# A change to a kernel

A Trainium2 kernel in raw Bass. Each change is traced through the code before it is run; then its result is given, and at the end why.

## The inputs

From the reference program:

~~~python
kernel_name = 'mk_gnn_preln_d4_gnn_r32_2cb539'
~~~

The reference program's inputs, by name, type and shape:

~~~text
x: float32 [3125, 128]
src: int32 [50000]
dst: int32 [50000]
edge_weight: float32 [50000]
L0_gnn_weight: float32 [128, 128]
L0_gnn_bias: float32 [128]
L1_gnn_Wl: float32 [128, 128]
L1_gnn_bl: float32 [128]
L1_gnn_Wr: float32 [128, 128]
L1_gnn_br: float32 [128]
L2_gnn_gat_W0: float32 [8, 128, 16]
L2_gnn_gat_a0_src: float32 [8, 16]
L2_gnn_gat_a0_dst: float32 [8, 16]
L2_gnn_gat_W1: float32 [8, 128, 128]
L2_gnn_gat_a1_src: float32 [8, 128]
L2_gnn_gat_a1_dst: float32 [8, 128]
L2_gnn_gcn_W0: float32 [128, 128]
L2_gnn_gcn_W1: float32 [128, 128]
L3_gnn_t: float32 [10, 128]
L3_gnn_init_weight: float32 [1, 128, 128]
L3_gnn_root_weight: float32 [1, 1, 128, 128]
L3_gnn_bias: float32 [1, 1, 1, 128]
~~~

## The kernel

This version passes the check below. Parts that the changes do not touch are left out, as marked.

~~~python
from contextlib import ExitStack
import concourse.bass as bass
from concourse import mybir
F32, BF16 = mybir.dt.float32, mybir.dt.bfloat16
F32R = mybir.dt.float32r
I32, U32, I16 = mybir.dt.int32, mybir.dt.uint32, mybir.dt.int16
ALU = mybir.AluOpType
ACT = mybir.ActivationFunctionType
AX_X = mybir.AxisListType.X
AX_XY = mybir.AxisListType.XY
P = 128
D = 128
N = 3125
NB = -(-N // P)
NP = NB * P
E = 50000
NC = 392
# ... lines 18 to 20 left out
NBATCH = NC // BC
# ... lines 22 to 26 left out
SMALL, LARGE = 2.0 ** -110, 2.0 ** 110
# ... lines 28 to 32 left out
        self.sem, self.n = sem, 0
    def do(self, instruction):
        self.n += 1
        instruction.then_inc(self.sem, 1)
        return self.n
# ... lines 38 to 41 left out
        self.sem, self.base = sem, base
    def at(self, n):
        return self.base + n
class Signal:
    def __init__(self, sem):
        self.sem, self.end = sem, 0
# ... lines 48 to 50 left out
class Windows:
    def __init__(self, e, table, tag, most=N):
        self.e, self.table, self.tag, self.most, self.regs, self.v = e, table, tag, most, [], []
    def load(self, c0):
        self.free()
        e = self.e
        self.c0 = c0
        self.regs = [e.alloc_register(f"{self.tag}_{c0}_{k}") for k in range(BC)]
        e.reg_load(self.regs, self.table[0:1, c0:c0 + BC])
        self.v = [e.snap(r, donate=True, min_val=0, max_val=self.most) for r in self.regs]
# ... lines 61 to 68 left out
    def of(self, ap, c):
# ... lines 70 to 74 left out
    def __init__(self, at, word, end=WORDS):
        self.at, self.word, self.end = at, word, end
# ... lines 77 to 79 left out
    def get(self, shape, dt=F32, parts=P):
        n = 1
        for s in shape:
            n *= s
        v = self.at(self.word, shape, dt, parts)
        self.word += n if dt in (F32, I32, U32) else -(-n // 2)
        assert self.word <= self.end, "the arena is full"
        return v
# ... lines 88 to 91 left out
def build(nc, a, out):
    ctx = ExitStack()
    with ctx:
        sem = lambda name: ctx.enter_context(nc.semaphore(name))
        arena_at = -(-nc.sbuf_base // 64) * 64
        arena = ctx.enter_context(nc.sbuf_tensor("arena", [P, WORDS], F32))
        banks = ctx.enter_context(nc.psum_tensor("banks", [P, 8, 512], F32))
        ctx.enter_context(nc.allow_non_contiguous_dma(reason="columns of single words, in small numbers"))
        def at(word, shape, dt=F32, parts=P):
            n = 1
            for s in shape:
                n *= s
            w = n if dt in (F32, I32, U32) else -(-n // 2)
            assert word + w <= WORDS, (word, w)
            v = arena[0:parts, word:word + w]
            if dt != F32:
                v = v.bitcast(dt)
            if len(shape) == 2:
                v = v.rearrange("p (a b) -> p a b", b=shape[1])
            if len(shape) == 3:
                v = v.rearrange("p (a b c) -> p a b c", b=shape[1], c=shape[2])
            return v
# ... lines 114 to 118 left out
        x_rows = dram("x_rows", [NP, D])
# ... lines 120 to 131 left out
        ident = wide[:, P:2 * P]
        identb = keep.get([P], BF16)
# ... lines 134 to 150 left out
        ACC0 = at(keep_end, [NP])
# ... lines 152 to 177 left out
        NG = len(groups())
# ... lines 179 to 192 left out
        class FirstNorm:
# ... lines 194 to 200 left out
            def load(self, e):
                f, h = N // P, N // P // 2
                rows = lambda b0, b1: a["x"][b0 * P:b1 * P, :].rearrange("(b p) f -> p b f", p=P)
                e.dma_start(self.X[:, 0:h, :], rows(0, h)).then_inc(self.x_in.sem, 16)
                e.dma_start(self.X[:, h:f, :], rows(h, f)).then_inc(self.x_in.sem, 16)
                e.dma_start(self.X[0:N - f * P, f, :], a["x"][f * P:N, :]).then_inc(self.x_in.sem, 16)
            def variances(self, e):
# ... lines 208 to 215 left out
                e.tensor_scalar_add(self.rs, self.mv[:, :, 1], 1e-5).then_inc(self.var.sem, 1)
            def scales(self, e):
# ... lines 218 to 220 left out
                e.scalar_tensor_tensor(self.shift, self.mv[:, :, 0], -1.0, self.rs, ALU.mult, ALU.mult).then_inc(self.rooted.sem, 1)
            def rows(self, e):
                e.wait_ge(self.var.sem, self.var.at(1))
                e.activation(self.rs, self.rs, ACT.Sqrt).then_inc(self.std.sem, 1)
# ... lines 225 to 229 left out
            def store(self, e):
                for g, (b0, n) in enumerate(groups()):
                    e.wait_ge(self.made.sem, self.made.at(g + 1))
                    e.dma_start(blocks(h_table)[:, b0:b0 + n, :], self.X[:, b0:b0 + n, :]).then_inc(norm_stored, 16)
        def block_end(b):
            return NC if b == NB - 1 else (b + 1) * P // 8 + 6
        def setup():
# ... lines 237 to 239 left out
            s0 = Space(at, scratch.word)
# ... lines 241 to 268 left out
            def load(e, k, z):
                v = {"s": a["src"], "d": a["dst"], "w": a["edge_weight"]}[k]
                e.dma_start(raw[k][:, 0:T - 1, :], v[0:(T - 1) * P * P].rearrange("(t p e) -> p t e", p=P, e=P)).then_inc(z, 16)
                e.dma_start(raw[k][0:nf, T - 1, :], v[(T - 1) * P * P:full * P].rearrange("(p e) -> p e", e=P)).then_inc(z, 16)
                e.dma_start(raw[k][nf:nf + 1, T - 1, 0:E - full * P], v[full * P:E].rearrange("(p e) -> p e", p=1)).then_inc(z, 16)
# ... lines 274 to 291 left out
            def pe(e):
# ... lines 293 to 295 left out
                for j, (v, o, t, n) in enumerate(turns):
                    if j >= 4:
                        e.wait_ge(table_copied, j - 3)
                    e.transpose(banks[:, j % 4, 0:n], v[0:n, t, :], ident[0:n, 0:n]).then_inc(turned_edges, 1)
# ... lines 300 to 305 left out
            def dve(e):
# ... lines 307 to 325 left out
                e.tensor_scalar(rf[:, T - 1, :], df[:, T - 1, :], df[:, T - 1, 0:1], None, ALU.subtract).then_inc(rel_made, 1)
# ... lines 327 to 375 left out
        def layer_norm_dve(e, ln, X, Y, space):
            var, std = ln
            stats, mv, rs = space.get([NB, 6]), space.get([NB, 2]), space.get([NB])
# ... lines 379 to 385 left out
            e.tensor_scalar_add(rs, mv[:, :, 1], 1e-5).then_inc(var.sem, 1)
# ... lines 387 to 393 left out
        def layer_norm_act(e, ln, space):
            var, std = ln
            space.get([NB, 8])
            rs = space.get([NB])
            e.wait_ge(var.sem, var.at(1))
            e.activation(rs, rs, ACT.Sqrt).then_inc(std.sem, 1)
        def load_x(e, X, landed):
            f = N // P
            e.dma_start(X[:, 0:f, :], a["x"][0:f * P, :].rearrange("(b p) f -> p b f", p=P)).then_inc(landed, 16)
            e.dma_start(X[0:N - f * P, f, :], a["x"][f * P:N, :]).then_inc(landed, 16)
# ... lines 404 to 407 left out
        l0_kept, l0_shared, l0_counted, l0_acc = sem("l0_kept"), sem("l0_shared"), sem("l0_counted"), sem("l0_acc")
        l1_x_in, l1_x_stored, l1_h_stored = ([sem(f"l1_{v}{k}") for k in range(2)] for v in ("x_in", "x_stored", "h_stored"))
        l1_h_made, l1_split, l1_turned = sem("l1_h_made"), sem("l1_split"), sem("l1_turned")
        l1_product, l1_evicted, l1_added, l1_diagonal, l1_degrees = (sem(f"l1_{v}") for v in ("product", "evicted", "added", "diagonal", "degrees"))
# ... lines 412 to 415 left out
        PACKS = [(sum(SIZES[:k]), n) for k, n in enumerate(SIZES)]
# ... lines 417 to 419 left out
        QUADS = [(b, min(QUAD, NB - b)) for b in range(0, NB, QUAD)]
        NQ = len(QUADS)
# ... lines 422 to 430 left out
        def rounded_from(name, word, columns):
            skip = word % 8
            return rounded(name, word - skip, columns + skip)[:, skip:]
# ... lines 434 to 436 left out
        TURN = 27
# ... lines 438 to 446 left out
            return CF.rearrange("p (b w) -> p b w", w=ROWW)[:, b0:b0 + n, 0:P]
        def counts_of(b, d0, n=1):
            return C[:, b, d0 * P:(d0 + n) * P]
# ... lines 450 to 456 stand in the diff
                self.pack, self.quad, self.b = pack, quad, b
                b0, n = PACKS[pack]
                self.first, self.last = b == b0, b == b0 + n - 1
                self.sum = pack * NQ + quad
        UNITS = [Unit(k, q, b) for k, (b0, n) in enumerate(PACKS) for q in range(NQ) for b in range(b0, b0 + n)]
        APART = 2
# ... lines 463 to 469 stand in the diff
            s2 = Space(at, L0_at)
            R, RX, RBANK = L0_RING, 4, 4
            W1 = WIN + 1
            CC = NB * W1
# ... lines 474 to 479 left out
            columns = s2.get([CC + 1], I16)
            LO, KEY = s2.get([NC]), s2.get([NC])
            STEP = s2.aligned([NC], I32)
            X, Hh = ([s2.get([D]) for _ in range(2)] for _ in range(2))
            W0, B0 = s2.get([D]), s2.get([D])
            stats, mv, rs = ([s2.get([n]) for _ in range(2)] for n in (6, 2, 1))
            temp = Space(at, keep_end)
# ... lines 487 to 502 stand in the diff
                e.wait_ge(norm_stored, 16 * NG)
                e.iota(columns, [[1, CC + 1]], base=0, channel_multiplier=0).then_inc(l0_room, 1)
                for c in range(NC):
                    if c >= R:
                        e.wait_ge(l0_summed, c - R + 1)
                    gather(e, G[:, c % R, :], h_table, SRC[:, c:c + 1]).then_inc(gathered[c % R], 16)
# ... lines 509 to 515 stand in the diff
                load(0)
                load(1)
                by_block = lambda v: v.rearrange("p (b w) -> p b w", b=NB)
                def save(b0, b1, z):
# ... lines 520 to 524 left out
                def rows_back(b0, b1, z):
                    e.dma_start(early.Xs[:, b0:b1, :], blocks(x_rows)[:, b0:b1, :]).then_inc(z, 16)
                    e.dma_start(early.Hs[:, b0:b1, :], blocks(h_rows)[:, b0:b1, :]).then_inc(z, 16)
                saved = 0
# ... lines 529 to 538 stand in the diff
                        e.wait_ge(l0_counted, block_end(1))
                        save(0, 2, adj_first)
                        e.wait_ge(loops_made, 1)
# ... lines 542 to 544 left out
                    while saved < MOST and UNITS[units_until[saved] - 1].slot + 2 < n.slot + 12:
                        save_pack(saved)
                        saved += 1
                        if saved == MOST:
                            e.wait_ge(adj_first, 32)
                            e.wait_ge(adj_most, 16 * MOST)
                            early.load(e)
                            for k2 in range(2):
                                stored = 16 * len(range(k2, b + 1, 2))
                                e.wait_ge(l1_x_stored[k2], stored)
                                e.wait_ge(l1_h_stored[k2], stored)
                            rows_back(0, early.MOST_ROWS, early.rows_in[0].sem)
                            assert early.MOST_ROWS <= b + 1
                assert saved == MOST
                rows_stored(e)
                rows_back(early.MOST_ROWS, NB, early.rows_in[1].sem)
                for k in range(MOST, len(PACKS)):
                    save_pack(k)
            def dve(e):
# ... lines 564 to 576 left out
                do(e.tensor_tensor(STEP[:, 0:NC - 1], FI[:, 1:NC], FI[:, 0:NC - 1], ALU.subtract))
                settle()
                e.memset(ACC0[:, N + 1:NP], 0.0).then_inc(l0_keys, 1)
                e.wait_ge(l0_room, 1)
                ready = {}
                def marks(g):
# ... lines 583 to 585 left out
                    ready["S"] = do(e.tensor_tensor(S[:, g % 2, :, 0:WIN], iota_w.unsqueeze(1).broadcast_to([P, BC, WIN]),
                                                    REL[:, c0:c0 + BC].unsqueeze(2).broadcast_to([P, BC, WIN]), ALU.is_equal))
                def weigh(g):
                    c0 = g * BC
                    e.wait_ge(own, ready["S"])
                    e.tensor_tensor(S[:, g % 2, :, 0:WIN], S[:, g % 2, :, 0:WIN],
                                    WT[:, c0:c0 + BC].unsqueeze(2).broadcast_to([P, BC, WIN]), ALU.mult).then_inc(l0_spread, 1)
# ... lines 593 to 606 stand in the diff
                def variance(n):
                    e.wait_ge(own, ready[n.b])
                    e.tensor_scalar_add(rs[n.k], mv[n.k][:, 1:2], 1e-5).then_inc(early.var.sem, 1)
                def inverse(n):
                    e.wait_ge(early.std.sem, early.std.at(n.b + 1))
                    ready[n.b] = do(e.reciprocal(rs[n.k], rs[n.k]))
                def normal(n):
                    e.wait_ge(own, ready[n.b])
# ... lines 615 to 621 stand in the diff
                def high(n):
                    e.wait_ge(l1_h_made, n.b + 1)
                    ready[n.b] = do(e.tensor_copy(part_of(n.b, 0), Hh[n.k]))
                def low(n):
                    e.wait_ge(own, ready[n.b])
                    if n.b >= LOWS:
                        e.wait_ge(l1_product, units_until[pack_of[n.b - LOWS]])
                    e.tensor_tensor(part_of(n.b, 1), Hh[n.k], part_of(n.b, 0), ALU.subtract).then_inc(l1_split, 1)
                def added(i):
                    u = UNITS[i]
                    total = banks[:, 4 + u.sum % 2, 0:QUADS[u.quad][1] * P].rearrange("p (b f) -> p b f", f=P)
                    e.wait_ge(l1_product, i + 1)
                    if u.pack == 0:
                        if u.quad == 0:
                            e.wait_ge(adj_first, 16)
                        e.tensor_copy(agg_quad(u.quad), total).then_inc(l1_added, 1)
                    else:
                        e.wait_ge(l1_added, u.sum - NQ + 1)
                        e.tensor_tensor(agg_quad(u.quad), agg_quad(u.quad), total, ALU.add).then_inc(l1_added, 1)
# ... lines 641 to 646 left out
                def first_loops():
                    e.wait_ge(l0_counted, block_end(1))
                    for b in range(2):
                        x = e.scalar_tensor_tensor(LOOPS[:, b, :], identb, SMALL, counts_of(b, b), ALU.mult, ALU.add)
                    x.then_inc(loops_made, 1)
                def last_degrees(lo, hi):
                    e.wait_ge(l0_counted, NC)
                    if lo == 0:
                        e.wait_ge(own, ready["degrees"])
                    do(e.tensor_reduce(part_degrees[:, lo:hi], C[:, lo:hi, NCOUNTED * P:], AX_X, ALU.add))
                def degrees(n, lo, hi):
                    e.wait_ge(l0_counted, block_end(n.b))
                    if "degrees" in ready:
                        e.wait_ge(own, ready["degrees"])
                    into = part_degrees if n.b else odeg1
                    ready["degrees", n.b] = do(e.tensor_reduce(into[:, lo:hi], C[:, lo:hi, n.b * P:(n.b + 1) * P], AX_X, ALU.add))
                def degrees_added(n):
                    e.wait_ge(own, ready["degrees", n.b])
                    if n.b:
                        ready["degrees"] = do(e.tensor_tensor(odeg1, odeg1, part_degrees, ALU.add))
                thirds = {8: (0, 9), 9: (9, 17), 18: (17, NB)}
# ... lines 668 to 678 stand in the diff
                         13: high, 14: low}
                step_at = {}
                for n in NODES:
                    for s, f in steps.items():
                        step_at.setdefault(n.slot + s, []).append((f, n))
                marks(0)
                weigh(0)
                for c in range(LAST + 1):
                    if c < NC:
# ... lines 688 to 690 left out
                        e.tensor_scalar(BY_LO[:, kx, :], columns[:, 0:P], LO[:, c:c + 1], None, ALU.is_equal)
                        e.tensor_scalar(BY_HI_D[:, kx, 0:CC], columns[:, 0:CC], KEY[:, c:c + 1], None, ALU.is_equal).then_inc(l0_onehot, 1)
# ... lines 693 to 702 left out
                    if c == NODES[2].slot:
                        first_loops()
                    if c in last_at:
# ... lines 706 to 713 stand in the diff
                        e.tensor_tensor(windows_in(j)[:, :, 0], windows_in(j)[:, :, 0], SH[:, (j - 1) % 4, :], ALU.add).then_inc(l0_shared, 1)
                settle()
                do(e.tensor_tensor(odeg1, odeg1, part_degrees, ALU.add))
                e.wait_ge(l1_evicted, len(UNITS))
                settle()
                e.tensor_reduce(indeg, indeg_in.rearrange("p k b -> p b k"), AX_X, ALU.add).then_inc(l1_degrees, 1)
            def pe(e):
                e.wait_ge(early.first.sem, early.first.at(32))
                for c in range(LAST + 1):
                    if c < NC:
                        k, kx = c % R, c % RX
                        if c >= RBANK:
                            e.wait_ge(l0_acc, c - RBANK + 1)
                        e.wait_ge(l0_onehot, c + 1)
                        e.matmul(banks[:, c % RBANK, W1:CS], BY_LO[:, kx, :], BY_HI_D[:, kx, 0:CC], start=True, stop=True, skip_group_check=True)
                        e.wait_ge(l0_spread, c // BC + 1)
                        e.wait_ge(gathered[k], 16 * (c // R + 1))
                        e.matmul(banks[:, c % RBANK, 0:W1], G[:, k, :], S[:, c // BC % 2, c % BC, :], start=False, stop=True, skip_group_check=True).then_inc(l0_summed, 1)
# ... lines 732 to 749 stand in the diff
                            if j == 0:
                                e.wait_ge(l1_evicted, i + 1)
                                e.wait_ge(l1_split, u.b + 1)
                                if u.first and u.sum >= 2:
                                    e.wait_ge(l1_added, u.sum - 1)
                            x = e.matmul(banks[:, 4 + u.sum % 2, 0:columns], part_of(u.b, j), CT[i % 2][:, 0:columns],
                                         start=(u.first and j == 0), stop=(u.last and j == 1), skip_group_check=True)
                            if j == 1:
                                x.then_inc(l1_product, 1)
            def act(e):
                first, steps = Windows(e, FI, "l0"), Windows(e, STEP, "l0s", WIN)
                root_at = {n.slot + 8: n for n in NODES}
                take_at = {u.slot + 1: i for i, u in enumerate(UNITS)}
                assert len(root_at) == NB and len(take_at) == len(UNITS)
                e.wait_ge(l0_keys, 1)
                for c in range(LAST + 1):
                    if 1 <= c <= NC:
# ... lines 767 to 772 left out
                        e.activation(SH[:, j % 4, :].unsqueeze(2), steps.column(windows_in(j), j), ACT.Copy).then_inc(l0_kept, 1)
                    if 3 <= c < NC + 3:
                        j = c - 3
                        if j % BC == 0:
                            first.load(j)
# ... lines 778 to 780 left out
                        e.activation(first.of(C, j), windows_in(j)[:, 1:, 0:WIN], ACT.Copy, scale=SMALL).then_inc(l0_counted, 1)
                        if j:
                            e.wait_ge(l0_acc, j)
                        e.activation(first.of(ACC0, j), windows_in(j)[:, 0, 0:WIN], ACT.Copy).then_inc(l0_acc, 1)
                    if c in root_at:
                        n = root_at[c]
                        e.wait_ge(early.var.sem, early.var.at(n.b + 1))
                        e.activation(rs[n.k], rs[n.k], ACT.Sqrt).then_inc(early.std.sem, 1)
                    if c in take_at:
                        i = take_at[c]
                        u = UNITS[i]
                        columns = QUADS[u.quad][1] * P
# ... lines 793 to 800 stand in the diff
        def l0_edges_done(e):
            e.wait_ge(l0_acc, NC)
        def layer0_nodes(begin):
            s3 = Space(at, keep_end)
            s3.get([NP])
            X, Hh = s3.get([NB, D]), s3.get([NB, D])
            W0, B0 = s3.get([D]), s3.get([D])
# ... lines 808 to 813 left out
            def sp(e):
                begin(e)
                e.dma_start(W0, a["L0_gnn_weight"]).then_inc(weights.sem, 16)
                e.dma_start(B0, a["L0_gnn_bias"].partition_broadcast(P)).then_inc(weights.sem, 16)
                e.wait_ge(tail.sem, tail.at(1))
                load_x(e, X, x_in.sem)
                e.wait_ge(made.sem, made.at(1))
                e.dma_start(blocks(x_rows), X).then_inc(stored.sem, 16)
                e.dma_start(blocks(h_rows), Hh).then_inc(stored.sem, 16)
# ... lines 823 to 831 left out
            def dve(e):
                begin(e)
                e.memset(X[:, NB - 1, :], 0.0).then_inc(tail.sem, 1)
# ... lines 835 to 842 left out
                layer_norm_dve(e, ln, X, Hh, Space(at, ln_at)).then_inc(made.sem, 1)
# ... lines 844 to 846 left out
        def rows_stored(e):
            for k in range(2):
                e.wait_ge(l1_x_stored[k], 16 * len(range(k, NB, 2)))
                e.wait_ge(l1_h_stored[k], 16 * len(range(k, NB, 2)))
        class Early:
# ... lines 852 to 868 left out
            def load(self, e):
                f = self.weights.sem
                e.dma_start(self.Wl, a["L1_gnn_Wl"]).then_inc(f, 16)
                e.dma_start(self.Wr, a["L1_gnn_Wr"]).then_inc(f, 16)
                for j, v in enumerate(("bl", "br")):
                    e.dma_start(self.bias[j], a[f"L1_gnn_{v}"].partition_broadcast(P)).then_inc(f, 16)
                e.dma_start(self.WT[:, 0:D].rearrange("p (h k) -> p h k", h=H), gat[0]["W"].rearrange("h f k -> f h k")).then_inc(f, 16)
                e.dma_start(self.WT[:, D + H:2 * D + H], a["L2_gnn_gcn_W0"]).then_inc(f, 16)
                for j, v in enumerate(("src", "dst")):
                    e.dma_start(self.av[j], gat[0][v].rearrange("h k -> (h k)").partition_broadcast(P)).then_inc(f, 16)
# ... lines 879 to 881 left out
        def layer1_nodes(begin):
            X = at(keep_end + NP, [NB, D])
# ... lines 884 to 889 left out
            Ht = [s5.get([4 * D]) for _ in range(2)]
# ... lines 891 to 893 left out
            turned, copied, product, added = node_turned.use(NG), node_copied.use(NG), node_product.use(NG), node_added.use(NG)
# ... lines 895 to 898 left out
            def sp(e):
# ... lines 900 to 904 left out
                e.dma_start(X, blocks(x_rows)).then_inc(x_in.sem, 16)
# ... lines 906 to 911 left out
                e.dma_start(blocks(x_rows), X).then_inc(stored.sem, 16)
            def pe(e):
                begin(e)
                for g, (b0, n) in enumerate(groups()):
                    k = g % 2
                    e.wait_ge(rows_in[k].sem, rows_in[k].at(16 * (g // 2 + 1)))
                    if g >= 2:
                        e.wait_ge(copied.sem, copied.at(g - 1))
                    for i in range(n):
                        x = e.transpose(banks[:, 6 + k, i * P:(i + 1) * P], Hl[k][:, i, :], ident)
                    x.then_inc(turned.sem, 1)
                    e.wait_ge(copied.sem, copied.at(g + 1))
# ... lines 924 to 931 left out
            def act(e):
                begin(e)
                for g, (b0, n) in enumerate(groups()):
                    k = g % 2
                    e.wait_ge(turned.sem, turned.at(g + 1))
                    if g >= 2:
                        e.wait_ge(product.sem, product.at(g - 1))
                    e.activation(Ht[k][:, 0:n * P], banks[:, 6 + k, 0:n * P], ACT.Copy).then_inc(copied.sem, 1)
# ... lines 940 to 946 left out
            def dve(e):
# ... lines 948 to 981 left out
                layer_norm_dve(e, ln, X, H2, Space(at, ln_at)).then_inc(made.sem, 1)
            return Stage(sp=sp, act=act, dve=dve, pe=pe, done=done)
        n1_turned, n1_copied, n1_x_made, n1_vec, n1_table, n1_rows = (sem(f"n1_{v}") for v in ("turned", "copied", "x_made", "vec", "table", "rows"))
        n1_scaled = sem("n1_scaled")
        def layer1_tables(begin, early):
            ROW = 2 * D + 2 * H
            GR = groups()
            T0 = early.T0
            left = iter(early.left[3:])
            Ht, H2t = ([next(left).get([4 * D]) for _ in range(2)] for _ in range(2))
            t2, sq, H2 = ([next(left).get([4, D]) for _ in range(2)] for _ in range(3))
            space = next(left)
            stats = [space.get([4, 6]) for _ in range(2)]
            mv = [space.get([4, 2]) for _ in range(2)]
            rs, shift = ([space.get([4]) for _ in range(2)] for _ in range(2))
            rd, nrm = space.get([NB]), space.get([NB])
            X_of = lambda g: early.Xs[:, GR[g][0]:GR[g][0] + GR[g][1], :]
            H_of = lambda g: early.Hs[:, GR[g][0]:GR[g][0] + GR[g][1], :]
            LATE_ROWS = early.MOST_ROWS // 4
            rows_at = {0: early.rows_in[0], LATE_ROWS: early.rows_in[1]}
            product, added, made = node_product.use(NG), node_added.use(NG), node_made.use(NG)
            turned, copied = node_turned.use(NG), node_copied.use(NG)
            stored, tabled = node_stored[0].use(16 * NG), tables_stored.use(32 * NG)
            ln_in, ln_out = ln_var.use(NG), ln_std.use(NG)
            def landed(e):
                e.wait_ge(early.weights.sem, early.weights.at(early.landed))
# ... lines 1008 to 1010 left out
            def sp(e):
                for g, (b0, n) in enumerate(GR):
                    e.wait_ge(n1_x_made, g + 1)
                    e.dma_start(blocks(x_rows)[:, b0:b0 + n, :], X_of(g)).then_inc(stored.sem, 16)
# ... lines 1015 to 1029 stand in the diff
                    e.wait_ge(copied.sem, copied.at(g + 1))
                    if g >= 2:
                        e.wait_ge(added.sem, added.at(g - 1))
                    for q in range(n):
                        o = banks[:, k, q * D:(q + 1) * D]
                        e.matmul(o, Ht[k][:, q * P:(q + 1) * P], early.Wl, start=True, stop=True)
                        x = e.matmul(banks[:, 2 + k, q * D:(q + 1) * D], agg_of(b0 + q), early.Wr, start=True, stop=True)
                    x.then_inc(product.sem, 1)
                def turn_made(g):
                    b0, n = GR[g]
# ... lines 1040 to 1042 left out
                    for q in range(n):
                        x = e.transpose(banks[:, 7, q * P:(q + 1) * P], H2[g % 2][:, q, :], ident)
                    x.then_inc(n1_turned, 1)
                def tables(g):
                    b0, n = GR[g]
# ... lines 1048 to 1050 left out
                    for b in range(b0, b0 + n):
                        if b >= 2:
                            e.wait_ge(n1_rows, b - 1)
# ... lines 1054 to 1065 stand in the diff
                        tables(t - 3)
# ... lines 1067 to 1078 stand in the diff
                    if g >= 2:
                        e.wait_ge(n1_squared, g - 1)
                    for q in range(n):
# ... lines 1082 to 1085 left out
                def root(g):
                    n = GR[g][1]
                    e.wait_ge(ln_in.sem, ln_in.at(g + 1))
                    e.activation(rs[g % 2][:, 0:n], rs[g % 2][:, 0:n], ACT.Sqrt).then_inc(ln_out.sem, 1)
                def normed(g):
                    n, k = GR[g][1], g % 2
# ... lines 1092 to 1094 left out
                    for q in range(n):
                        x = e.activation(H2[k][:, q, :], X_of(g)[:, q, :], ACT.Relu, bias=shift[k][:, q:q + 1], scale=rs[k][:, q:q + 1])
                    x.then_inc(made.sem, 1)
                def copy_made(g):
                    n = GR[g][1]
                    if g >= 2:
                        e.wait_ge(n1_table, GR[g - 1][0])
                    e.wait_ge(n1_turned, g + 1)
                    e.activation(H2t[g % 2][:, 0:n * P], banks[:, 7, 0:n * P], ACT.Copy).then_inc(n1_copied, 1)
                def tables(g):
                    b0, n = GR[g]
                    for b in range(b0, b0 + n):
                        e.wait_ge(n1_table, b + 1)
# ... lines 1108 to 1122 stand in the diff
                        normed(t - 2)
                    if t >= 3:
                        tables(t - 3)
            def dve(e):
                do, settle = dve_own.do, lambda: dve_own.settle(e)
                def rectified(g):
                    b0, n = GR[g]
# ... lines 1130 to 1136 left out
                    do(e.tensor_tensor(v, p1, early.bias[0].unsqueeze(1).broadcast_to([P, n, D]), ALU.add))
# ... lines 1138 to 1143 left out
                def residual(g):
# ... lines 1145 to 1151 left out
                    if g in rows_at:
                        e.wait_ge(rows_at[g].sem, rows_at[g].at(32))
# ... lines 1154 to 1166 left out
                    e.tensor_scalar_add(rs[k][:, 0:n], mv[k][:, 0:n, 1], 1e-5).then_inc(ln_in.sem, 1)
                def scales(g):
# ... lines 1169 to 1172 left out
                    e.scalar_tensor_tensor(shift[k][:, 0:n], mv[k][:, 0:n, 0], -1.0, rs[k][:, 0:n], ALU.mult, ALU.mult).then_inc(n1_scaled, 1)
# ... lines 1174 to 1178 left out
                for j, at_j in enumerate((D, 2 * D + H)):
# ... lines 1180 to 1182 left out
                    e.tensor_tensor(pr, early.WT[:, 0:D], early.av[j], ALU.mult).then_inc(n1_vec, 1)
                    e.wait_ge(n1_vec, 2 * j + 1)
                    e.tensor_reduce(early.WT[:, at_j:at_j + H], pr.rearrange("p (h k) -> p h k", h=H), AX_X, ALU.add).then_inc(n1_vec, 1)
# ... lines 1186 to 1197 left out
        def scores(i, turn, Hn, V, ES, space, begin):
            K = D // H if i == 0 else D
            Wg, av, pr = (space.get([H, K]) for _ in range(3))
            Ht = [space.get([4 * D]) for _ in range(2)]
            turned, copied, product, added = node_turned.use(NG), node_copied.use(NG), node_product.use(NG), node_added.use(NG)
# ... lines 1203 to 1211 left out
            def pe(e):
                begin(e)
                e.wait_ge(sc_vec, turn + 1)
                for g, (b0, n) in enumerate(groups()):
                    k = g % 2
                    if g >= 2:
                        e.wait_ge(copied.sem, copied.at(g - 1))
                    for q in range(n):
                        x = e.transpose(banks[:, 6 + k, q * P:(q + 1) * P], Hn[:, b0 + q, :], ident)
                    x.then_inc(turned.sem, 1)
                    e.wait_ge(copied.sem, copied.at(g + 1))
# ... lines 1223 to 1227 left out
            def act(e):
                for g, (b0, n) in enumerate(groups()):
                    k = g % 2
                    e.wait_ge(turned.sem, turned.at(g + 1))
                    if g >= 2:
                        e.wait_ge(product.sem, product.at(g - 1))
                    e.activation(Ht[k][:, 0:n * P], banks[:, 6 + k, 0:n * P], ACT.Copy).then_inc(copied.sem, 1)
# ... lines 1235 to 1277 left out
        def layer2_edges(i, begin, nodes):
# ... lines 1279 to 1305 left out
            AP = [space.get([BC, 3, H + 1], BF16) for _ in range(R3)]
# ... lines 1307 to 1360 left out
            def dve(e):
# ... lines 1362 to 1418 left out
                def maxima(b):
# ... lines 1420 to 1434 left out
                    e.tensor_tensor(DF[k2], ZT[k3], MM, ALU.subtract).then_inc(e2_less, 1)
# ... lines 1436 to 1451 left out
                def split(b):
                    k3 = b % R3
                    hi, mid, lo = (AP[k3][:, :, k, :] for k in range(3))
# ... lines 1455 to 1457 left out
                    e.tensor_tensor(RST, A[k3], hi, ALU.subtract).then_inc(e2_rest, 1)
# ... lines 1459 to 1461 left out
                    e.tensor_tensor(lo, RST, mid, ALU.subtract).then_inc(e2_split, 1)
# ... lines 1463 to 1499 left out
            def pe(e):
# ... lines 1501 to 1509 left out
                def turn(b):
# ... lines 1511 to 1514 left out
                    e.transpose(banks[:, 0, :].bitcast(BF16)[:, 0:P], OHW[b % 2], identb).then_inc(e2_turned, 1)
# ... lines 1516 to 1521 left out
                def turn_logits(b):
# ... lines 1523 to 1525 left out
                    e.transpose(banks[0:64, 2, 0:P], Z[b % 2], ident).then_inc(e2_zt, 1)
# ... lines 1527 to 1541 left out
                def turn_back(b):
# ... lines 1543 to 1545 left out
                    e.transpose(banks[:, 3, P:P + 64], DF[b % 2], ident[0:64, 0:64]).then_inc(e2_back, 1)
                def sums(c):
# ... lines 1548 to 1564 left out
                    e.matmul(weights_in(c), AP[k3][:, j, :, :].rearrange("p k h -> p (k h)"), OH[b % RO][:, j, :],
                             start=False, stop=True, skip_group_check=True).then_inc(e2_mm, 1)
# ... lines 1567 to 1586 left out
            def act(e):
# ... lines 1588 to 1597 left out
                def turned(b):
# ... lines 1599 to 1686 left out
        def layer2_nodes0(begin, rows, turn=0):
# ... lines 1688 to 1760 left out
        def layer2_mid(begin):
# ... lines 1762 to 1769 left out
            product, turned, scored = node_product.use(NG), node_turned.use(NG), node_tail.use(NG)
            copied, added, made = node_copied.use(NG), node_added.use(NG), node_made.use(NG)
# ... lines 1772 to 1855 left out
            def dve(e):
# ... lines 1857 to 1868 left out
                def scale(g):
# ... lines 1870 to 1985 left out
        def weights_t(begin, bank, room, rows=tuple(range(STEPS))):
# ... lines 1987 to 2021 left out
        def u_part(sb, j, rows=HALF):
            p, w = part_at(sb, j)
            return U_parts[p if sb < LAST else slice(p.start, p.start + rows), w:w + D]
        def u_high(sb, rows=HALF):
            return u_part(sb, 0, rows)
        def rows_of(v, sb, rows=HALF):
# ... lines 2028 to 2031 left out
        class EndNodes:
# ... lines 2033 to 2165 left out
            def scales(self, e, g):
                b0, n = self.SPANS[g]
                rs = self.rs[:, b0:b0 + n]
# ... lines 2169 to 2199 left out
            def pe_at(self, e, p, q):
                first, second = self.begins.get(p), self.ends.get(p)
                turned = NBATCH + min(p, NBATCH)
# ... lines 2203 to 2296 left out
        def diffusion(begin, ends):
# ... lines 2298 to 2355 left out
            def turned_in(bank, q, n=P):
                return banks[0:n, bank, q * P:(q + 1) * P]
# ... lines 2358 to 2613 left out
        def output(begin):
# ... lines 2615 to 2620 left out
            turned, copied, product, added = node_turned.use(NG), node_copied.use(NG), node_product.use(NG), node_added.use(NG)
# ... lines 2622 to 2685 left out
        GR = low.get([2 * D + H])
# ... lines 2687 to 2840 left out
        def any_sums(layer, begin):
            kind = (SUM0, SUM1)[layer]
# ... lines 2843 to 2994 left out
        def regular_stages():
            early = Early()
# ... lines 2997 to 3095 left out
~~~

## The check

Each version is built for the chip and then run in the instruction-level simulator with its race detector on. The run must end, and the outputs must be finite and agree with the reference within bounds. A version can fail by a data race, a semaphore race, a deadlock, NaN or inf, wrong values, a read of memory that it has not written, or a refusal by the build. The simulator fills memory that was never written with NaN and refuses most reads of bytes that still belong to an earlier tile. The race detector takes semaphore waits and drains, with what follows from them, as order. Queue order serves between TensorE's matmuls and transposes, except in the row-tile case below; on another engine it does not order a compute instruction's write after an earlier compute instruction's read, whatever the distance. It also counts as data races, when nothing orders them, two engines on one PSUM bank and 32-partition quadrant, reads included; two matmuls from different row tiles of one tiling mode into one bank and quadrant; and two Pool instructions in which different Q7 cores both read or both write the same 16 partitions, the cores being counted from each operand's start partition. A wait on an engine's compute instruction covers its earlier compute instructions. Most reads of SBUF or PSUM bytes last written under another tensor's name are refused, padding included.

## Change 1, to the kernel above

~~~diff
--- before.py
+++ after.py
@@ -450,7 +450,7 @@
         class Node:
             def __init__(self, b):
                 self.b, self.k, self.turn = b, b % 2, b // 2 + 1
-                self.slot = TURN + b * P // 8 if b < NB - 1 else TURN + (b - 1) * P // 8 + 3
+                self.slot = TURN + b * P // 8 if b < NB - 2 else NC + 1 + 2 * (b - NB + 2)
         NODES = [Node(b) for b in range(NB)]
         class Unit:
             def __init__(self, pack, quad, b):
@@ -463,7 +463,9 @@
         for i, u in enumerate(UNITS):
             b0, n = PACKS[u.pack]
             ready = NODES[b0 + n - 1].slot + 15
-            u.slot = max(ready, UNITS[i - 1].slot + APART) if i else ready
+            u.slot = max(ready, UNITS[i - 1].slot + (1 if UNITS[i - 1].alone else APART)) if i else ready
+            u.alone = u.slot > NC + 3
+        FREE = next(i for i, u in enumerate(UNITS) if u.alone)
         units_until = [sum(u.pack <= k for u in UNITS) for k in range(len(PACKS))]
         pack_of = [k for k, (b0, n) in enumerate(PACKS) for b in range(n)]
         def layer0_edges(early):
@@ -487,16 +489,20 @@
             LOI, HII, HI = temp.get([NC], I32), temp.get([NC], I32), temp.get([NC])
             CT = [turned_counts[:, k * QUAD * P:(k + 1) * QUAD * P] for k in range(2)]
             LOOPS = at(loops_at, [2, P], BF16)
-            turned_in = banks[:, 6, :].bitcast(BF16)
+            turned_in = lambda i: banks[:, 2 + i % 2 if i >= FREE else 6, :].bitcast(BF16)
             windows_in = lambda c: banks[:, c % RBANK, 0:CS].rearrange("p (b w) -> p b w", w=W1)
-            OUT = banks[:, 7, 0:D]
+            X_late = early.left[14].get([2, D])
+            X_of = lambda n: X[n.k] if n.b < NB - 2 else X_late[:, n.b - NB + 2, :]
+            OUT = lambda b: banks[:, 7 if b < NB - 1 else 1, 0:D]
             at_slot = {}
             for n in NODES:
                 at_slot.setdefault(n.slot, []).append(("rows", n.b, 0))
             for i, u in enumerate(UNITS):
                 at_slot.setdefault(u.slot, []).append(("turn", i, 0))
                 for j in range(2):
-                    at_slot.setdefault(u.slot + 3 + j, []).append(("sum", i, j))
+                    at_slot.setdefault(u.slot + (2 if u.alone else 3 + j), []).append(("sum", i, j))
+            at_slot[UNITS[-1].slot - 4].append(("rows of group", 0, 0))
+            at_slot[UNITS[-1].slot - 1].append(("rows of group", 1, 0))
             LAST = UNITS[-1].slot + 7
             def pool(e):
                 setup_done(e)
@@ -509,7 +515,7 @@
             def sp(e):
                 def load(b):
                     rows = min(P, N - b * P)
-                    e.dma_start(X[b % 2][0:rows, :], a["x"][b * P:b * P + rows, :]).then_inc(l1_x_in[b % 2], 16)
+                    e.dma_start(X_of(NODES[b])[0:rows, :], a["x"][b * P:b * P + rows, :]).then_inc(l1_x_in[b % 2], 16)
                 e.wait_ge(norm_stored, 16 * NG)
                 e.dma_start(W0, a["L0_gnn_weight"]).then_inc(early.first.sem, 16)
                 e.dma_start(B0, a["L0_gnn_bias"].partition_broadcast(P)).then_inc(early.first.sem, 16)
@@ -529,10 +535,12 @@
                 for n in NODES:
                     b, k = n.b, n.k
                     e.wait_ge(early.added.sem, early.added.at(b + 1))
-                    e.dma_start(x_rows[b * P:(b + 1) * P, :], X[k]).then_inc(l1_x_stored[k], 16)
+                    if NB - 2 <= b + 2 < NB:
+                        load(b + 2)
+                    e.dma_start(x_rows[b * P:(b + 1) * P, :], X_of(n)).then_inc(l1_x_stored[k], 16)
                     e.wait_ge(l1_h_made, b + 1)
                     e.dma_start(h_rows[b * P:(b + 1) * P, :], Hh[k]).then_inc(l1_h_stored[k], 16)
-                    if b + 2 < NB:
+                    if b + 2 < NB - 2:
                         e.wait_ge(l1_x_stored[k], 16 * n.turn)
                         load(b + 2)
                     if b == 2:
@@ -593,14 +601,14 @@
                 def bias(n):
                     e.wait_ge(early.first.sem, early.first.at(32))
                     e.wait_ge(l1_x_in[n.k], 16 * n.turn)
-                    ready[n.b] = do(e.tensor_tensor(X[n.k], X[n.k], B0, ALU.add))
+                    ready[n.b] = do(e.tensor_tensor(X_of(n), X_of(n), B0, ALU.add))
                 def residual(n):
                     e.wait_ge(early.product.sem, early.product.at(n.b + 1))
                     e.wait_ge(own, ready[n.b])
-                    e.tensor_tensor(X[n.k], X[n.k], OUT, ALU.add).then_inc(early.added.sem, 1)
+                    e.tensor_tensor(X_of(n), X_of(n), OUT(n.b), ALU.add).then_inc(early.added.sem, 1)
                 def statistics(n):
                     e.wait_ge(early.added.sem, early.added.at(n.b + 1))
-                    ready[n.b] = do(e.bn_stats(stats[n.k], X[n.k]))
+                    ready[n.b] = do(e.bn_stats(stats[n.k], X_of(n)))
                 def aggregate(n):
                     e.wait_ge(own, ready[n.b])
                     ready[n.b] = do(e.bn_aggr(mv[n.k], stats[n.k]))
@@ -615,7 +623,7 @@
                     if n.b >= 2:
                         e.wait_ge(l1_split, n.b - 1)
                         e.wait_ge(l1_h_stored[n.k], 16 * (n.turn - 1))
-                    ready[n.b] = do(e.tensor_scalar(Hh[n.k], X[n.k], mv[n.k][:, 0:1], rs[n.k], ALU.subtract, ALU.mult))
+                    ready[n.b] = do(e.tensor_scalar(Hh[n.k], X_of(n), mv[n.k][:, 0:1], rs[n.k], ALU.subtract, ALU.mult))
                 def rectified(n):
                     e.wait_ge(own, ready[n.b])
                     e.tensor_scalar_max(Hh[n.k], Hh[n.k], 0.0).then_inc(l1_h_made, 1)
@@ -668,11 +676,11 @@
                 degrees_at = {n.slot + k: (n, lo, hi) for n in NODES[:NCOUNTED] for k, (lo, hi) in thirds.items()}
                 degrees_added_at = {n.slot + 19: n for n in NODES[:NCOUNTED]}
                 assert len(degrees_at) == 3 * NCOUNTED
-                last_at = {NODES[-1].slot + 5 + k: (lo, min(lo + 5, NB)) for k, lo in enumerate(range(0, NB, 5))}
+                last_at = {NODES[-1].slot + k: (lo, lo + 5) for k, lo in zip((5, 16, 18, 20, 22), range(0, NB, 5))}
                 added_at, diagonal_at = {}, {}
                 for i, u in enumerate(UNITS):
                     if u.last:
-                        added_at[u.slot + 6] = i
+                        added_at.setdefault(u.slot + (3 if u.alone else 6), []).append(i)
                     if i + 1 == units_until[u.pack]:
                         diagonal_at[u.slot + 2] = u.pack
                 steps = {-2: bias, 4: residual, 5: statistics, 6: aggregate, 7: variance, 10: inverse, 11: normal, 12: rectified,
@@ -706,8 +714,8 @@
                         last_degrees(*last_at[c])
                     if c in diagonal_at:
                         diagonal(diagonal_at[c])
-                    if c in added_at:
-                        added(added_at[c])
+                    for i in added_at.get(c, []):
+                        added(i)
                     if 3 <= c < NC + 2:
                         j = c - 2
                         e.wait_ge(l0_kept, j + 1)
@@ -732,18 +740,26 @@
                     for kind, i, j in at_slot.get(c, []):
                         if kind == "rows":
                             e.wait_ge(l0_acc, block_end(i))
-                            if i:
+                            if 0 < i < NB - 1:
                                 e.wait_ge(early.added.sem, early.added.at(i))
-                            e.matmul(OUT, ACC0[:, i * P:(i + 1) * P], W0, start=True, stop=True, skip_group_check=True).then_inc(early.product.sem, 1)
+                            e.matmul(OUT(i), ACC0[:, i * P:(i + 1) * P], W0, start=True, stop=True, skip_group_check=True).then_inc(early.product.sem, 1)
                         elif kind == "turn":
                             u = UNITS[i]
                             s0, n = QUADS[u.quad]
                             e.wait_ge(l0_acc, block_end(u.b))
-                            if i:
+                            if i == FREE:
+                                e.wait_ge(l0_acc, NC)
+                            elif i > FREE + 1:
+                                e.wait_ge(l1_evicted, i - 1)
+                            elif i and i < FREE:
                                 e.wait_ge(l1_evicted, i)
                             for s in range(n):
-                                x = e.transpose(turned_in[:, s * P:(s + 1) * P], counts_of(s0 + s, u.b), identb)
+                                x = e.transpose(turned_in(i)[:, s * P:(s + 1) * P], counts_of(s0 + s, u.b), identb)
                             x.then_inc(l1_turned, 1)
+                        elif kind == "rows of group":
+                            if i == 0:
+                                e.wait_ge(l1_evicted, FREE)
+                            early.turn_rows(e, i)
                         else:
                             u = UNITS[i]
                             columns = QUADS[u.quad][1] * P
@@ -793,8 +809,10 @@
                         e.wait_ge(l1_turned, i + 1)
                         if i >= 2:
                             e.wait_ge(l1_product, i - 1)
-                        e.activation(CT[i % 2][:, 0:columns], turned_in[:, 0:columns], ACT.Copy, scale=LARGE,
+                        e.activation(CT[i % 2][:, 0:columns], turned_in(i)[:, 0:columns], ACT.Copy, scale=LARGE,
                                      accum_out=indeg_in[:, u.quad, u.b:u.b + 1]).then_inc(l1_evicted, 1)
+                    if c in (UNITS[-1].slot - 3, UNITS[-1].slot):
+                        early.copy_rows(e, 0 if c < UNITS[-1].slot else 1)
                 first.free()
                 steps.free()
             return Stage(sp=sp, act=act, pool=pool, dve=dve, pe=pe)
@@ -1015,15 +1033,22 @@
                     e.wait_ge(n1_rows, b0 + n)
                     e.dma_start(blocks(value_table)[:, b0:b0 + n, :], T0[:, b0:b0 + n, 0:2 * D + H]).then_inc(tabled.sem, 16)
                     e.dma_start(blocks(ed_table[0])[:, b0:b0 + n, :], T0[:, b0:b0 + n, 2 * D + H:]).then_inc(tabled.sem, 16)
+            def turn_rows(e, g):
+                if g in rows_at:
+                    e.wait_ge(rows_at[g].sem, rows_at[g].at(32))
+                if g:
+                    e.wait_ge(copied.sem, copied.at(g))
+                for q in range(GR[g][1]):
+                    x = e.transpose(banks[:, 6, q * P:(q + 1) * P], H_of(g)[:, q, :], ident)
+                x.then_inc(turned.sem, 1)
+            def copy_rows(e, g):
+                n = GR[g][1]
+                if g >= 2:
+                    e.wait_ge(product.sem, product.at(g - 1))
+                e.wait_ge(turned.sem, turned.at(g + 1))
+                e.activation(Ht[g % 2][:, 0:n * P], banks[:, 6, 0:n * P], ACT.Copy).then_inc(copied.sem, 1)
+            early.turn_rows, early.copy_rows = turn_rows, copy_rows
             def pe(e):
-                def turn_rows(g):
-                    if g in rows_at:
-                        e.wait_ge(rows_at[g].sem, rows_at[g].at(32))
-                    if g:
-                        e.wait_ge(copied.sem, copied.at(g))
-                    for q in range(GR[g][1]):
-                        x = e.transpose(banks[:, 6, q * P:(q + 1) * P], H_of(g)[:, q, :], ident)
-                    x.then_inc(turned.sem, 1)
                 def products(g):
                     b0, n = GR[g]
                     k = g % 2
@@ -1054,12 +1079,10 @@
                         e.matmul(banks[:, 4 + b % 2, 0:ROW], H2t[g % 2][:, (b - b0) * P:(b - b0 + 1) * P], early.WT, start=True, stop=True).then_inc(n1_table, 1)
                 begin(e)
                 landed(e)
-                turn_rows(0)
-                turn_rows(1)
                 products(0)
                 for t in range(NG + 3):
                     if t + 2 < NG:
-                        turn_rows(t + 2)
+                        turn_rows(e, t + 2)
                     if t + 1 < NG:
                         products(t + 1)
                     if t >= 3:
@@ -1067,12 +1090,6 @@
                     if 2 <= t < NG + 2:
                         turn_made(t - 2)
             def act(e):
-                def copy_rows(g):
-                    n = GR[g][1]
-                    if g >= 2:
-                        e.wait_ge(product.sem, product.at(g - 1))
-                    e.wait_ge(turned.sem, turned.at(g + 1))
-                    e.activation(Ht[g % 2][:, 0:n * P], banks[:, 6, 0:n * P], ACT.Copy).then_inc(copied.sem, 1)
                 def squares(g):
                     b0, n = GR[g]
                     e.wait_ge(n1_rect, g + 1)
@@ -1108,15 +1125,13 @@
                         e.activation(T0[:, b, :], banks[:, 4 + b % 2, 0:ROW], ACT.Copy).then_inc(n1_rows, 1)
                 begin(e)
                 landed(e)
-                copy_rows(0)
-                copy_rows(1)
                 for t in range(NG + 3):
                     if 2 <= t < NG + 2:
                         root(t - 2)
                     if t >= 3:
                         copy_made(t - 3)
                     if t + 2 < NG:
-                        copy_rows(t + 2)
+                        copy_rows(e, t + 2)
                     if t < NG:
                         squares(t)
                     if 2 <= t < NG + 2:
~~~

### Trace

1. Hunks in order.
 - Node.slot: nodes 23 and 24 move.
 - Unit.slot: spacing 1 once `alone`; new `FREE`.
 - `turned_in(i)`: bank 6, or 2/3. `X_late` in `early.left[14]`. `OUT(b)`: bank 7, or 1 for the last node. Sum slots change. Two "rows of group" entries are added.
 - sp: `load` goes through `X_of`; loads 23 and 24 are issued earlier, without the `l1_x_stored` wait.
 - dve: `X_of`, `OUT(n.b)`, `last_at`, and lists in `added_at`.
 - pe: waits for rows and turns; calls `early.turn_rows`.
 - act: `turned_in(i)`; calls `early.copy_rows`.
 - layer1_tables: both helpers are hoisted, and groups 0 and 1 leave its pe and act.

2. Slots. NB = 25, NC = 392. Node 22 sits at 27+352 = 379, node 23 at 393, node 24 at 395 (formerly 395 and 398). Roots fall at 387, 401, 403, all distinct, so `len(root_at) == NB` holds. Bias runs at 391 and 393, residual at 397 and 399, low at 407 and 409. The last pack is ready at 410.

3. Does PE reach node 23 or 24 too early? The rows matmul of 23 waits `l0_acc` ≥ 390, and that of 24 waits 392. ACT gives j=391 at c = 394, needing edge matmuls that PE issued by c = 391. Neither wait is circular.

4. Bank 1 for node 24. Edge windows use bank `c % 4`; the last one in bank 1 is c = 389. `l0_acc` ≥ 392 follows ACT's last window read, and ACT's counts read follows DVE's window add through its semaphores. Dropping the `early.added` wait for i = 24 is matched by the bank change; i = 23 still waits for node 22's residual on bank 7.

5. Banks 2 and 3 for late units. `alone` means slot > 395. Unit FREE waits `l0_acc` ≥ NC, so no window is alive. FREE+1 uses the other bank, behind FREE in the PE queue. FREE+2 waits `l1_evicted` ≥ FREE+1, which covers eviction of FREE, the earlier user of that bank. In general i waits i−1, covering unit i−2. Four blocks of 128 bf16 take 1 KiB, inside one bank.

6. Sum and turn order. An alone unit at s has both sums at s+2, and at_slot lists sum i before turn i+2. Across the border, a non-alone unit at s0 has sums at s0+3 and s0+4, while the next starts at s0+2 or later with sums at s0+4 or later, appended after. Order is kept. ACT's take i at s+1 waits `l1_product` ≥ i−1, which PE supplies at slot s. No cycle.

7. Could `added` run out of order, +6 against +3? After a last unit at s0 the next last unit of a two-block pack sits at s0+3 at the earliest, added at s0+6: the same slot, and the list keeps i order. Only one-block packs at the border would invert it (s0+5). SIZES is left out; nothing printed shows such a pack. The PE wait `l1_added` ≥ u.sum−1 then refers to DVE work whose products PE has already issued.

8. `last_at`: 400, 411, 413, 415, 417 for lo 0, 5, 10, 15, 20, complete to 25. NQ = 7 if QUAD is 4 (512 fp32 per bank), so the last pack has at least 7 units, its last slot is at least 416 and LAST at least 423. All five run before the final `settle()`.

9. Early loads. At b = 21 SP waits added(22), then loads 23; at b = 22 it loads 24 after node 22's residual at c = 383. DVE's biases at 391 and 393 do not feed these. `l1_x_in[1]` reaches 16·12 only with load 23, issued after load 21 was consumed. X[0] and X[1] are not reloaded after nodes 21 and 22, so the missing store wait protects nothing. `rows_stored` still waits the totals, 16·13 and 16·12.

10. Node 24 loads 3125−3072 = 53 rows. What is in rows 53–127 of `X_late[:,1]`? Formerly they held old X data. Now they hold what `early.left[14]` held. `early.load` and `rows_back` fill their buffers only after `adj_first` and `adj_most`, which suggests freed count columns: small finite bf16 values, finite as fp32 words. Then the 1e-5 keeps the root positive. The line defining `left` is left out, so this is not proved.

11. Is that space free when load 23 is issued? It is ordered if it follows the `saved == MOST` block, whose b is not printed; `early.MOST_ROWS <= b + 1` puts it late. If b were 21 or more, the load would precede the waits on the saves. At 7 units × 2 slots per block against 16 per node, units keep pace, so a block near b = 19 or 20 is plausible. layer1_tables takes left[3] to left[13], so entry 14 collides with none of those.

12. Early group rows. `UNITS[-1].slot - 4` and −1 are turn slots of the dense last pack, so the keys exist. PE waits `l1_evicted` ≥ FREE, freeing bank 6, and `rows_in[0]` ≥ 32. ACT copies group 0 at slot−3; PE's group 1 at slot−1 waits `copied.at(1)`; ACT copies group 1 at slot. No cycle.

13. Ht writes (left[3], left[4]) now happen inside the edge stage, without `begin`. ACT waits `turned`, PE waited for the row DMA, and SP issued that after `adj_most`; so old readers of that space are behind by the same chain that guards Hs.

14. Tables stage: `products(0)` writes banks 0 and 2. PE's last sum waited for `l1_evicted` of every unit, so ACT reads of bank 2 are done. Bank 1's residual read precedes `l1_split` 25, also awaited. `early.turn_rows` is needed only when pe is emitted; the construction order in regular_stages is left out.

15. `low` waits for products of `pack_of[n.b - LOWS]`, now 2 or 3 slots earlier; units past 395 move up about twice as densely, so the margin is not seen to shrink to a cycle.

16. No fault follows from the printed lines. The riskiest access is load 23 into `X_late`, ordered by the SP block `e.wait_ge(adj_most, 16 * MOST)` if that block falls before b = 21. A pass is expected; a race there is the main alternative.

Verdict before the run: it passes the check (chance of passing: 72 in 100).

### Result

The version passed the check.

## Why change 1 passed

A near version deadlocked:

~~~text
DeadlockException: Deadlock detected!
simulate(): machine quiescent with 5 timeline(s) still parked — deadlock:
  The program has branches, so an instruction said to be still to come may never run.
  Core 0: DVE is stuck at I-40304 (EventSemaphore, just before kernel.py:1192): l1_added (Sem160) is 69 and must be >= 70. Everything found on this core that adds to it has run; DVE I-40296 (TensorTensor, kernel.py:648) is the last in program order.
  Core 0: PE is stuck at I-59387 (EventSemaphore, just before kernel.py:1060): l1_added (Sem160) is 69 and must be >= 70. Everything found on this core that adds to it has run; DVE I-40296 (TensorTensor, kernel.py:648) is the last in program order.
[cut]
~~~

From that version to this one:

~~~diff
--- before.py
+++ after.py
@@ -681,5 +681,5 @@
                 for i, u in enumerate(UNITS):
                     if u.last:
-                        added_at[u.slot + (3 if u.alone else 6)] = i
+                        added_at.setdefault(u.slot + (3 if u.alone else 6), []).append(i)
                     if i + 1 == units_until[u.pack]:
                         diagonal_at[u.slot + 2] = u.pack
@@ -715,6 +715,6 @@
                     if c in diagonal_at:
                         diagonal(diagonal_at[c])
-                    if c in added_at:
-                        added(added_at[c])
+                    for i in added_at.get(c, []):
+                        added(i)
                     if 3 <= c < NC + 2:
                         j = c - 2
~~~

The place where it could most easily have broken is the DVE schedule of `added`. The earlier kernel used one delay, `added_at[u.slot + 6] = i`, with units at least `APART = 2` slots apart, so every key was distinct.

The change mixes two delays. A last unit at slot s that is not `alone` is added at s+6. An `alone` last unit at s+3 is added at (s+3)+3, the same key. After a non-alone unit the next unit comes at s+2 at the earliest and the one after that at s+3, so a two-block pack at the border likely gives this collision; `SIZES` is not printed.

`added_at.setdefault(..., []).append(i)` with `for i in added_at.get(c, [])` keeps both, in unit order. The near version assigned `= i`, so the later unit replaced the earlier.

Its message fits: `l1_added` "is 69 and must be >= 70", and everything that adds to it has run. Seventy fits 7 quads times 10 packs, so one `added` call was never emitted. The waits on the full count, on DVE and PE, could not be met. The rule comes from the code: one dict key holds one value, and each call gives one increment.

On a chip. No chip run of this version is shown, and a pass in the simulator leaves that open.

The trace in hindsight. The forecast was right. Step 7 decided it: it found the shared slot s0+6 and closed it with "the list keeps i order", which is exactly what the near version lacked.

One detail of step 6 is too wide: "which PE supplies at slot s" fails at the border. Where unit FREE−1, not `alone`, sits at s0, FREE at s0+2 and FREE+1 at s0+3, the second sum of FREE−1 comes at s0+4, one slot after the turn of FREE+1. No cycle follows, because the sums of FREE−1 wait for an eviction that ACT makes at s0+1. 

Step 7 rested on the left-out `SIZES`, steps 10 and 11 on the left-out `early.left` and on a guess where the `saved == MOST` block falls, step 13 on the unprinted layout of that space, and step 14 on the left-out construction order. The pass settles these for the simulator: no race at load 23, no refused read of rows 53 to 127 of `X_late` and no NaN from them in the outputs, no border inversion that mattered, and the row helpers existed when called.

To carry over. When a slot schedule keyed by a dict gains a second delay or spacing, check at the border whether two entries can reach one key, and count the emitted increments against the final semaphore wait.
